# A change to a kernel

A Trainium2 kernel in raw Bass. Each change is traced through the code before it is run; then its result is given, and at the end why.

## The inputs

The reference program's inputs, by name, type and shape:

~~~text
x: float32 [3125, 64]
src: int32 [100000]
dst: int32 [100000]
edge_attr_32: float32 [100000, 32]
edge_attr_64: float32 [100000, 64]
L0_gnn_W1: float32 [5, 64, 128]
L0_gnn_b1: float32 [5, 128]
L0_gnn_W2: float32 [5, 128, 64]
L0_gnn_b2: float32 [5, 64]
L0_gnn_We1: float32 [5, 32, 64]
L0_gnn_be1: float32 [5, 64]
L0_gnn_We2: float32 [5, 64, 64]
L0_gnn_be2: float32 [5, 64]
L0_gnn_res_w: float32 [5]
L0_gnn_dot_scale: float32 [5]
L0_gnn_ln_g: float32 [5, 64]
L0_gnn_ln_b: float32 [5, 64]
L1_gnn_weight: float32 [64, 64]
L1_gnn_bias: float32 [64]
L2_gnn_l1_wq: float32 [64, 128]
L2_gnn_l1_bq: float32 [128]
L2_gnn_l1_wk: float32 [64, 128]
L2_gnn_l1_bk: float32 [128]
L2_gnn_l1_wv: float32 [64, 128]
L2_gnn_l1_bv: float32 [128]
L2_gnn_l1_ws: float32 [64, 64]
L2_gnn_l1_bs: float32 [64]
L2_gnn_l2_wq: float32 [64, 128]
L2_gnn_l2_bq: float32 [128]
L2_gnn_l2_wk: float32 [64, 128]
L2_gnn_l2_bk: float32 [128]
L2_gnn_l2_wv: float32 [64, 128]
L2_gnn_l2_bv: float32 [128]
L2_gnn_l2_ws: float32 [64, 64]
L2_gnn_l2_bs: float32 [64]
~~~

## The kernel

This version passes the check below. Parts that the changes do not touch are left out, as marked.

~~~python
from contextlib import ExitStack
import concourse.bass as bass
from concourse import mybir
ALU = mybir.AluOpType
ACT = mybir.ActivationFunctionType
F32 = mybir.dt.float32
BF16 = mybir.dt.bfloat16
I32 = mybir.dt.int32
U32 = mybir.dt.uint32
U16 = mybir.dt.uint16
U8 = mybir.dt.uint8
F8 = mybir.dt.float8e4
AX_X = mybir.AxisListType.X
P = 128
N = 3125
D = 64
E = 100000
DA = 32
LAYERS = 5
# ... lines 20 to 23 left out
EP = 125
ET = E // EP
GT = 8
QUAD = 4
# ... lines 28 to 33 left out
IDS = D + LAYERS * D
ROW = IDS + 2
# ... lines 36 to 42 left out
JB = 4
IB = ET // JB
CC = 20
NCHUNK = IB // CC
CS = 8
SR = 4
QT = IB // CS
QN = JB * QT
PL = -(-LAYERS // 2)
KEEPS = 5
# ... lines 53 to 57 left out
G_LAG, S_LAG = 1, 5
# ... lines 59 to 71 left out
class Chain:
    def __init__(self, eng, sem, base=0):
        self.eng, self.sem, self.base, self.n = eng, sem, base, 0
    def __call__(self, ins):
        self.n += 1
        ins.then_inc(self.sem, 1)
        self.eng.wait_ge(self.sem, self.base + self.n)
def graph_kernel(nc, x_in, src_in, dst_in, a32_in, a64_in, w1_in, b1_in, w2_in, b2_in, we1_in, be1_in,
                 we2_in, be2_in, resw_in, dots_in, lng_in, lnb_in, gw_in, gb_in, conv_in, out):
    with ExitStack() as ctx:
        def sb(name, shape, dt=F32):
            return ctx.enter_context(nc.sbuf_tensor(name, shape, dt))
        def sem(name):
            return ctx.enter_context(nc.semaphore(name))
# ... lines 86 to 98 left out
        onesb = sb("onesb", [P, P], BF16)
# ... lines 100 to 114 left out
        step2 = sb("step2", [P, 3])
# ... lines 116 to 118 left out
        ps = ctx.enter_context(nc.psum_tensor("ps", [P, 4096], F32))
        def carver(at=0):
            at = [at]
            def carve(*shape, dt=F32):
# ... lines 123 to 125 left out
                words = -(-n * {F32: 4, I32: 4, U32: 4, BF16: 2, U16: 2, U8: 1}[dt] // 4)
                v = big[:, at[0]:at[0] + words]
                at[0] += words
                assert at[0] <= BIG, (at[0], BIG)
                if dt != F32:
                    v = v.bitcast(dt)
                if len(shape) == 2:
                    v = v.rearrange("p (a b) -> p a b", a=shape[0])
                if len(shape) == 3:
                    v = v.rearrange("p (a b c) -> p a b c", a=shape[0], b=shape[1])
                return v
            carve.at = at
            return carve
        carve = carver()
        valid = carve(TILES, dt=BF16)
        b_base = carve.at[0]
        src_i = carve(ET, dt=I32)
        dst_i = carve(ET, dt=I32)
        tmp_i = carve(ET, dt=I32)
        after = carver(b_base)
        we1 = after(PL, P)
# ... lines 147 to 155 stand in the diff
        key = carve(ET)
        blk = carve(ET)
        cnt = carve(IB, W)
        shared = carve.at[0]
        ohv = [carve(JB * CC, 32, dt=BF16) for _ in range(2)]
        ohw = [carve(JB * CC, W + 1, dt=BF16) for _ in range(2)]
        carve = carver(shared)
        keyb = carve(2, CS * EP)
        blkb = carve(2, CS * EP, dt=BF16)
        lhot = carve(2, CS * EP + 4, dt=BF16)
        tabh = carve(IB + 1, 2, W, dt=BF16)
        keyS = carve(len(KEYS), EP)
        blkS = carve(len(KEYS), EP + 1, dt=BF16)
        stage = carve(SR, CS, ROW)
        attr = carve(SR, CS, DA)
        sidx = carve(SR, CS, dt=U32)
        late = carve.at[0]
        slotf = carve(ET)
        rank = carve(ET)
        first = carve(ET)
        junk = carve(TILES)
        junk2 = carve(CS, 2 * W)
        tmpk = carve(TILES)
        assert carve.at[0] - late >= (IB + 1) * W
# ... lines 180 to 206 left out
        assert 3 * TILES <= 5 * CS * EP
# ... lines 208 to 212 left out
        assert under.at[0] <= cnt_base + IB * W
# ... lines 214 to 227 left out
        assert carve.at[0] <= BIG - TILES // 2
# ... lines 229 to 235 left out
        c_base = carve.at[0]
# ... lines 237 to 249 left out
        assert carve.at[0] <= BIG - TILES // 2
# ... lines 251 to 257 left out
        assert carve.at[0] <= BIG - TILES // 2
# ... lines 259 to 275 left out
        assert carve.at[0] <= BIG - TILES // 2
        def bank(b, n=1):
            return ps[:, b * 512:(b + n) * 512]
        pacc = bank(0, 4)
        pA, pB, pC, pD = bank(4), bank(5), bank(6), bank(7)
# ... lines 281 to 283 left out
        ended = sem("ended")
        const_ready = sem("const_ready")
        p_chain = sem("p_chain")
        v_chain = sem("v_chain")
        x_loaded = sem("x_loaded")
        ids_loaded = sem("ids_loaded")
        tail_zeroed = sem("tail_zeroed")
        keys_ready = sem("keys_ready")
        key_turned = sem("key_turned")
        key_kept = sem("key_kept")
        key_stored = sem("key_stored")
        hots_made = sem("hots_made")
        counted = sem("counted")
        count_kept = sem("count_kept")
        sum_made = sem("sum_made")
        crossed = sem("crossed")
        key_loaded = [sem(f"key_loaded{r}") for r in range(2)]
        lhot_made = sem("lhot_made")
        looked = sem("looked")
        ranked = sem("ranked")
        slot_ready = sem("slot_ready")
# ... lines 305 to 312 stand in the diff
        e_biased = sem("e_biased")
        e_act = sem("e_act")
        e_down = sem("e_down")
        e_kept = sem("e_kept")
        stage_ready = sem("stage_ready")
        rows_sent = [sem(f"rows_sent{r}") for r in range(SR)]
        acc_ready = sem("acc_ready")
        acc_summed = sem("acc_summed")
        acc_read = sem("acc_read")
        row_loaded = [sem(f"row_loaded{r}") for r in range(RING)]
        row_pooled = [sem(f"row_pooled{r}") for r in range(RING)]
        cmat_zeroed = sem("cmat_zeroed")
        ids_masked = sem("ids_masked")
        hots_ready = sem("hots_ready")
        half_done = sem("half_done")
        dst_stored = [sem(f"dst_stored{r}") for r in range(2)]
        ohs_kept = sem("ohs_kept")
        dq_kept = sem("dq_kept")
        unpacked_stored = [sem(f"unpacked_stored{r}") for r in range(2)]
        c_added = [sem(f"c_added{m}") for m in range(GT)]
        total_made = sem("total_made")
# ... lines 334 to 404 left out
        def barrier(eng, name):
            eng.drain().then_inc(ended, 1)
            eng.wait_ge(ended, 5 * (PHASES.index(name) + 1))
        PE, DVE, SP = mybir.EngineType.PE, mybir.EngineType.DVE, mybir.EngineType.SP
# ... lines 409 to 419 left out
        def row_of(v, w):
            return v.rearrange("(o f) -> o f", o=1).to_broadcast([P, w])
        def over(v, n):
            return v.unsqueeze(2).to_broadcast([v.shape[0], v.shape[1], n])
        def each(v, n):
            return v.unsqueeze(1).to_broadcast([v.shape[0], n, v.shape[1]])
# ... lines 426 to 451 left out
        def past(i, k):
            return not isinstance(i, int) or i >= k
        def chunk(t, j, k):
            return t + (j + k) // JB, (j + k) % JB
# ... lines 456 to 463 left out
        def load_ids(eng, v, r, lo, hi, landed):
            for j in range(lo, hi):
                eng.dma_start(rowst[:, r, j, :], rows[bass.ds(v[r * (hi - lo) + j - lo], P), IDS:ROW]).then_inc(landed[r], 16)
        def halves(v, top):
            return [y.with_bounds(min_val=0, max_val=top) for x in v for y in (x & 0xFFFF, x >> 16)]
        def blocks(engine, at):
            _, v = nc.values_load_multi_w_load_instructions(
                pairs[0:1, :, :].rearrange("o a b -> o (a b)")[0:1, bass.ds(at * (GT // 2), GT)], engines=(engine,),
# ... lines 472 to 479 left out
        def bucket_of(engine, at):
            _, v = nc.values_load_multi_w_load_instructions(
                bucket[0:1, bass.ds(at * (GT // 2), GT)], engines=(engine,), min_val=0,
                max_val=((W * W - 1) << 16) + W * W - 1, skip_runtime_bounds_check_because=CLAMPED)
            return halves(v, W * W - 1)
        @block.sync
        def _(sp):
            sp.dma_start(src_i[0:EP, :], src_in.rearrange("(p t) -> p t", p=EP)).then_inc(ids_loaded, 16)
            sp.dma_start(dst_i[0:EP, :], dst_in.rearrange("(p t) -> p t", p=EP)).then_inc(ids_loaded, 16)
            a64_v = a64_in.rearrange("(p t) f -> p t f", p=EP)
            a32_v = a32_in.rearrange("(p t) f -> p t f", p=EP)
            def load_stage(t, j):
                tiles = bass.ds(j * IB + t * CS, CS)
                sp.dma_start(stage[0:EP, j, :, 0:D], a64_v[:, tiles, :]).then_inc(stage_loaded[j], 16)
                sp.dma_start(attr[0:EP, j, :, :], a32_v[:, tiles, :]).then_inc(stage_loaded[j], 16)
            for j in range(JB):
                load_stage(0, j)
            sp.wait_ge(const_ready, 1)
            sp.dma_start(rows[E:ROWS, :], zrow[0:P, :]).then_inc(tail_zeroed, 16)
            sp.wait_ge(keys_ready, 1)
            flat1 = we1.rearrange("p a b -> p (a b)")
            for c in range(4):
                sp.dma_start(flat1[c * DA:(c + 1) * DA, 0:LAYERS * D].rearrange("p (l f) -> p l f", l=LAYERS),
                             we1_in.rearrange("l a b -> a l b")).then_inc(edge_weights, 16)
            for l in range(LAYERS):
# ... lines 505 to 511 stand in the diff
                sp.dma_start(blkT[a:b, :], blkS[0:b - a, k, 0:EP]).then_inc(key_stored, 16)
            sp.wait_ge(key_stored, 32 * len(KEYS))
            sp.wait_ge(counted, NCHUNK)
            keyT_v = keyT.rearrange("(q c) p -> q (c p)", c=CS)
            blkT_v = blkT.rearrange("(q c) p -> q (c p)", c=CS)
            def load_keys(t, j):
                r = j % 2
                own = bass.ds(j * QT + t, 1)
                sp.dma_start(keyb[0:EP, r, :], keyT_v[own, :].to_broadcast([EP, CS * EP])).then_inc(key_loaded[r], 16)
                sp.dma_start(blkb[:, r, :], blkT_v[own, :].to_broadcast([P, CS * EP])).then_inc(key_loaded[r], 16)
            load_keys(0, 0)
            load_keys(0, 1)
            def feed(t, j):
                i = t * JB + j
                if not past(i, QN - 2):
                    sp.wait_ge(ranked, i + 1)
                    hold(sp)
                    load_keys(*chunk(t, j, 2))
                if past(i, 1) and not past(i, QN - 3):
                    sp.wait_ge(rows_sent[(j - 1) % JB], (t + (j - 1) // JB) * (16 * CS) + 16 * CS)
                    hold(sp)
                    load_stage(*chunk(t, j, 3))
            def feed_more(t, j):
# ... lines 535 to 537 left out
                load_keys(*chunk(t, j, 2))
                sp.wait_ge(rows_sent[(j - 1) % JB], (t + (j - 1) // JB) * (16 * CS) + 16 * CS)
                hold(sp)
                load_stage(*chunk(t, j, 3))
            for j in range(JB):
                feed(0, j)
            with sp.Fori(1, QT - 1) as t:
                for j in range(JB):
                    feed_more(t, j)
            for j in range(JB):
                feed(QT - 1, j)
            for j in range(JB):
                sp.wait_ge(rows_sent[j], QT * 16 * CS)
# ... lines 551 to 619 left out
            with sp.Fori(0, LAYERS) as l:
# ... lines 621 to 628 left out
                for k, v in enumerate((resw_in, dots_in)):
                    sp.dma_start(cols[:, 2 + k:3 + k], layer(v).rearrange("(o u) -> o u", u=1).to_broadcast([P, 1])).then_inc(weights, 16)
                for k, v in enumerate((b2_in, lng_in, lnb_in)):
                    sp.dma_start(rowb[:, k, :], layer(v).to_broadcast([P, D])).then_inc(weights, 16)
# ... lines 633 to 660 left out
            load_pass(LAYERS * NG, slice(0, D))
# ... lines 662 to 666 left out
        def _(pool):
            chain = Chain(pool, p_chain)
            pool.memset(zerob[:, :], 0.0)
            pool.memset(onesb[:, :], 1.0)
# ... lines 671 to 687 left out
            pool.drain().then_inc(const_ready, 1)
            with pool.Fori(0, QT) as t:
                for j in range(JB):
# ... lines 691 to 693 left out
                    for c in range(CS):
                        pool.indirect_dma_start(
                            out=rows[:, :], out_offset=bass.IndirectOffsetOnAxis(ap=sidx[0:EP, j, c:c + 1], axis=0),
                            in_=stage[0:EP, j, c, :], in_offset=None).then_inc(rows_sent[j], 16)
# ... lines 698 to 700 left out
            def mask_ids(t, r):
# ... lines 702 to 704 left out
                if past(i, 2):
# ... lines 706 to 708 left out
                pool.tensor_tensor(dstl[:, span], rowst[:, r, :, 1], valid[:, span], ALU.mult)
                for k in range(2):
                    last = pool.tensor_tensor(idm[:, r % 2, k * GT:(k + 1) * GT], rowst[:, r, :, k], valid[:, span], ALU.mult)
# ... lines 712 to 732 left out
            pool.drain().then_inc(const_ready, 1)
# ... lines 734 to 749 left out
                edges(l * NG, bass.ds(l * D + D, D))
            barrier(pool, "L0")
            for name in PHASES[3:]:
                barrier(pool, name)
            edges(LAYERS * NG, slice(0, D))
        @block.scalar
        def _(act):
            for k, (a, b) in enumerate(KEYS):
                act.wait_ge(key_turned, 2 * k + 1)
                act.copy(keyS[0:b - a, k, :], pC[0:b - a, 0:EP]).then_inc(key_kept, 1)
                act.wait_ge(key_turned, 2 * k + 2)
                act.copy(blkS[0:b - a, k, 0:EP], pD[0:b - a, 0:EP]).then_inc(key_kept, 1)
            for s in range(NCHUNK):
                act.wait_ge(counted, s + 1)
                act.copy(cnt[:, s * CC:(s + 1) * CC, :], pAB[s % 2][:, 0:CC * W].rearrange("p (c w) -> p c w", c=CC)).then_inc(count_kept, 1)
            act.wait_ge(edge_weights, 16 * EDGE_DMAS)
            ups = ps[:, 0:2048].rearrange("p (b f) -> p b f", b=4)
            def bias(t, j, p):
                at = (t * JB + j) * 3 + p
                n = P if p < 2 else D
                act.wait_ge(e_up, at + 1)
# ... lines 771 to 787 stand in the diff
                i = t * JB + j
                act.wait_ge(attr_turned, i + 1)
                if past(i, 2):
                    act.wait_ge(e_up, i * 3 - 3)
# ... lines 792 to 813 stand in the diff
                i = t * U + r
                if past(i, 2):
                    act.wait_ge(unpacked_stored[r % 2], t * 32 + 16 * (r // 2))
                for h in range(2):
                    act.wait_ge(half_done, i * 2 + (h + 1))
                    hold(act)
                    for k in range(2):
                        at = h * 2 + k
                        act.activation(ohsT[:, r % 2, at * 512:(at + 1) * 512].bitcast(F8), bank(at), ACT.Copy, saturate=False,
                                       accum_out=dqr[:, r * 4 + at:r * 4 + at + 1]).then_inc(ohs_kept, 1)
                if r == U - 1:
                    act.wait_ge(ohs_kept, i * 4 + 4)
                    act.copy(dq.rearrange("p q k -> p (q k)")[:, bass.ds(t * (4 * U), 4 * U)], dqr).then_inc(dq_kept, 1)
                    act.wait_ge(dq_kept, t + 1)
            def more_ids(t, r, v):
                act.wait_ge(ids_masked, t * U + (r + 1))
                hold(act)
                load_ids(act, v, r, *ACT_SHARE, row_loaded)
            v = starts(SCALAR, 0, *ACT_SHARE)
            for r in range(RING):
                load_ids(act, v, r, *ACT_SHARE, row_loaded)
# ... lines 835 to 855 left out
            def copy_turned(first):
                for k, (a, b) in enumerate(CHUNKS):
                    act.wait_ge(n_turned, first + (k + 1))
                    act.copy(xT[:, a * P:b * P], pT[k % 2][0:D, 0:(b - a) * P]).then_inc(n_copied, 1)
            def table_parts(nth, all_ready):
                act.wait_ge(tab_ready, all_ready)
                act.copy(tabp[0], tab).then_inc(tab_hi, 1)
                act.wait_ge(tab_res, nth + 1)
                act.copy(tabp[1], tres).then_inc(tab_mid, 1)
            def upper(s, base, positive):
                if s.lag(2).live():
# ... lines 867 to 872 left out
                    else:
                        act.copy(parts[:, g.r, 0, :], msg[:, g.r % 2, :]).then_inc(hi_ready, 1)
            def middle(s, base):
                if s.live(3):
                    g = s.lag(3)
                    act.wait_ge(res_ready, base + g.i + 1)
                    act.copy(parts[:, g.r, 1, :], res[:, g.r % 2, :]).then_inc(mid_ready, 1)
# ... lines 880 to 910 left out
            def find_over(w, c):
# ... lines 912 to 914 left out
                span = slice(c * CW, (c + 1) * CW)
                act.activation(over_full[w % 2][:, span], craw[w % RAW][:, span], ACT.Relu, bias=step2[:, 2:3]).then_inc(over_made, 1)
            def log_counts(w, c):
# ... lines 918 to 920 left out
                span = slice(c * CW, (c + 1) * CW)
                act.activation(lnc[w % 2][:, span], cfull[w % 2][:, span], ACT.Ln, scale=2.0, bias=tiny[:, 0:1]).then_inc(ln_made, 1)
            def keep_counts(w, k):
                tau = w * TURNS + k
                if k % 2 == 0:
# ... lines 926 to 929 left out
                    act.copy(ct[:, tau % CTS, 0:n], bank(tau % 4)[:, 0:n]).then_inc(ct_kept_a, 1)
# ... lines 931 to 944 left out
            for n in range(2):
# ... lines 946 to 953 left out
                def exps(w, h):
                    at = n * W + w
                    act.wait_ge(bias_ready, at + 1)
                    act.activation(sm[:, w % 2, h, :], sm[:, w % 2, h, :], ACT.Exp, bias=nbias[:, w % 2, h:h + 1],
                                   accum_out=den[:, w % 2, h:h + 1]).then_inc(exp_made, 1)
                def keep_turned(w, slot):
                    tau = (n * W + w) * SLOTS + slot
                    if tau % 2:
# ... lines 962 to 966 left out
                        act.copy(pt[:, tau % 4, 0:cols_n], bank(4 + tau % 2)[:, 0:cols_n]).then_inc(p_kept_a, 1)
# ... lines 968 to 977 left out
            edge_pass(LAYERS * NG, True, slice(0, D))
            root(LAYERS + 4)
        @block.tensor
        def _(pe):
            pe.wait_ge(const_ready, 1)
            pe.wait_ge(keys_ready, 1)
            for k, (a, b) in enumerate(KEYS):
                for m, (src, to) in enumerate(((key, pC), (blk, pD))):
                    if k:
                        pe.wait_ge(key_kept, 2 * k - 1 + m)
                    pe.transpose(to[0:b - a, 0:EP], src[0:EP, a:b], ident[0:EP, 0:EP]).then_inc(key_turned, 1)
            for s in range(NCHUNK):
                pe.wait_ge(hots_made, s + 1)
                if s >= 2:
                    pe.wait_ge(count_kept, s - 1)
                for j in range(JB):
                    for c in range(CC):
                        last = pe.matmul(pAB[s % 2][32 * j:32 * j + 32, c * W:(c + 1) * W], ohv[s % 2][0:EP, j * CC + c, :],
                                         ohw[s % 2][0:EP, j * CC + c, 0:W], start=True, stop=True)
                last.then_inc(counted, 1)
            pe.wait_ge(sum_made, 1)
            pe.wait_ge(key_kept, 2 * len(KEYS))
            pe.matmul(pC[:, 0:W], sumj, csum, start=True, stop=True)
            pe.matmul(pC[:, 32:32 + W], prej, csum, start=True, stop=True).then_inc(crossed, 1)
# ... lines 1002 to 1008 stand in the diff
                if past(i, 1):
                    pe.wait_ge(attr_kept, i)
                own = attr[0:EP, j, :, :].rearrange("p c f -> p (c f)")
                for k in range(2):
                    last = pe.transpose(bank(7)[:, k * EP:(k + 1) * EP], own[:, k * P:(k + 1) * P], ident[0:EP, 0:EP])
                last.then_inc(attr_turned, 1)
            def look_up(t, j):
                i = t * JB + j
                pe.wait_ge(lhot_made, i + 1)
                if past(i, 1):
                    pe.wait_ge(slot_ready, i)
                for c in range(CS):
                    last = pe.matmul(bank(6)[:, c * 2 * W:(c + 1) * 2 * W], lhot[:, j % 2, c * EP:c * EP + P],
                                     tabh.rearrange("p i k w -> p (i k w)")[:, bass.ds(t * (CS * 2 * W) + c * 2 * W, 2 * W)], start=True, stop=True)
                last.then_inc(looked, 1)
            def edge_up(t, j, p):
                at = (t * JB + j) * 3 + p
                n = P if p < 2 else D
                if past(at, 1):
                    pe.wait_ge(e_biased, at)
                for c in range(4):
                    last = pe.matmul(bank(c)[0:n, 0:2 * EP], we1[c * DA:(c + 1) * DA, p, 0:n], attT[c * DA:(c + 1) * DA, j % 2, :],
                                     start=True, stop=True)
                last.then_inc(e_up, 1)
            def edge_down(t, j, p):
                i = t * JB + j
                n = P if p < 2 else D
                for h in range(2 if p < 2 else 1):
                    m = 2 * p + h
                    if past(i, 1) or m >= 2:
                        pe.wait_ge(e_kept, i * KEEPS + (0, -1, 1, 2, 3)[m])
# ... lines 1040 to 1052 stand in the diff
                look_up(t, j)
                i = t * JB + j
                pe.wait_ge(attr_kept, i + 1)
                edge_up(t, j, 0)
                if past(i, 1):
                    edge_down(*chunk(t, j, -1), 2)
                edge_up(t, j, 1)
                edge_down(t, j, 0)
                edge_up(t, j, 2)
                edge_down(t, j, 1)
            for j in range(JB):
                sort_step(0, j)
            with pe.Fori(1, QT) as t:
                for j in range(JB):
                    sort_step(t, j)
            edge_down(QT - 1, JB - 1, 2)
            pe.wait_ge(acc_ready, 1)
            for k, (src, at) in enumerate(((acc3[1], 0), (acc3[2], 3), (acc3[0], 0), (acc4, 3))):
                if k >= 2:
                    pe.wait_ge(acc_read, k - 1)
                for c in range(3):
                    a, b = c * 512, min((c + 1) * 512, TILES)
                    last = pe.matmul(bank(at + c)[:, 0:b - a], ones, src[:, a:b], start=True, stop=True)
                last.then_inc(acc_summed, 1)
            barrier(pe, "sorted")
            def count_group(t, r):
                i = t * U + r
                for h in range(2):
                    pe.wait_ge(hots_ready, i * 2 + (h + 1))
                    if past(i, 1):
                        pe.wait_ge(ohs_kept, i * 4 + (2 * h - 2))
                        pe.wait_ge(c_added[4 * h + 3], i)
                    for j in range(4):
                        m = 4 * h + j
                        for k in range(2):
                            pe.matmul(bank(2 * h + k)[:, j * P:(j + 1) * P], ohS[:, r % 2, m, k * P:(k + 1) * P], identb[:, :], start=True, stop=True)
                        last = pe.matmul(bank(4 + 2 * h + j // 2)[:, j % 2 * 2 * P:(j % 2 + 1) * 2 * P], ohD[:, r % 2, m, :], ohS[:, r % 2, m, :], start=True, stop=True)
# ... lines 1090 to 1097 left out
            pe.matmul(bank(0)[:, 0:W], onesf, degin[:, :], start=True, stop=True).then_inc(total_made, 1)
# ... lines 1099 to 1107 left out
            def open_sums():
                for b in range(4):
                    pe.matmul(bank(b), zerob[:, :], zerob[:, 0:1].to_broadcast([P, 512]), start=True, stop=False, skip_group_check=True)
# ... lines 1111 to 1116 left out
            def gather(g, j):
                q = j // QUAD
                for k in range(2):
                    at = ((q * 2 + k) * QUAD + j % QUAD) * P
                    for c in range(3):
                        last = pe.matmul(pG[g.r][:, j * D:(j + 1) * D], ohsR[:, g.r, at:at + P].bitcast(F8),
# ... lines 1123 to 1129 left out
            def scatter(g, j, w):
                for c in range(3):
                    last = pe.matmul(pacc[:, bass.ds(w[j], D)], hot[:, g.r, j * P:(j + 1) * P], parts[:, g.r, c, j * D:(j + 1) * D],
                                     start=False, stop=False, skip_group_check=True)
                return last
            def turn_over(s, w, base, nth):
                to, of = s.lag(S_LAG), s.lag(G_LAG)
                if s.live(S_LAG):
                    scatter_ready(to, base, nth)
                if s.live(G_LAG):
                    gather_ready(of, base, nth)
                for j in range(GT):
                    if s.live(G_LAG):
                        got = gather(of, j)
                    if s.live(S_LAG):
                        put = scatter(to, j, w)
                if s.live(G_LAG):
                    got.then_inc(gathered, 1)
                if s.live(S_LAG):
                    put.then_inc(scattered, 1)
            with pe.Fori(0, LAYERS) as l:
# ... lines 1151 to 1178 left out
                pe.drain().then_inc(summed, 1)
            barrier(pe, "L0")
            def plain_pass(base, nth):
# ... lines 1182 to 1187 left out
                pe.drain().then_inc(summed, 1)
# ... lines 1189 to 1205 left out
            def turn_counts(w, k):
# ... lines 1207 to 1211 left out
                for a, v in enumerate(range(4 * k, min(4 * k + 4, W))):
                    last = pe.transpose(bank(tau % 4)[:, a * P:(a + 1) * P], cfull[w % 2][:, v * P:(v + 1) * P], ident[:, :])
                last.then_inc(ct_turned, 1)
            def sum_rows(w, k):
# ... lines 1216 to 1219 left out
                for a, v in enumerate(range(4 * k, min(4 * k + 4, W))):
                    last = pe.matmul(bank(4 + w % 2)[:, 0:D], ct[:, tau % CTS, a * P:(a + 1) * P], hsrc[:, v, :], start=(v == 0), stop=(v == W - 1))
                last.then_inc(ct_used, 1)
                if k == TURNS - 1:
                    pe.nop(nofuse=True)
                    pe.drain().then_inc(row_summed, 1)
# ... lines 1226 to 1233 left out
            for n in range(2):
# ... lines 1235 to 1247 left out
                def scores(w, c, h):
# ... lines 1249 to 1252 left out
                    pe.matmul(bank(sigma % 4)[:, 0:b - a], qT[h * D:(h + 1) * D, w * P:(w + 1) * P], kT[h * D:(h + 1) * D, a:b],
                              start=True, stop=True).then_inc(s_made, 1)
                def turn_p(w, slot):
# ... lines 1256 to 1260 left out
                    for i, v in enumerate(range(4 * b, min(4 * b + 4, W))):
                        last = pe.transpose(bank(4 + tau % 2)[:, i * P:(i + 1) * P], sm[:, w % 2, h, v * P:(v + 1) * P], ident[:, :])
                    last.then_inc(p_turned, 1)
                def weigh(w, slot):
# ... lines 1265 to 1270 left out
                    for i, v in enumerate(range(4 * b, min(4 * b + 4, W))):
                        last = pe.matmul(bank(6 + h)[:, 0:D], pt[:, tau % 4, i * P:(i + 1) * P], vN[:, v, h * D:(h + 1) * D],
                                         start=(v == 0), stop=(v == W - 1))
                    last.then_inc(pt_used, 1)
                    if b == len(SC) - 1:
                        pe.drain().then_inc(o_made, 1)
# ... lines 1277 to 1292 left out
        def _(dve):
            chain = Chain(dve, v_chain)
# ... lines 1295 to 1302 left out
            dve.scalar_tensor_tensor(key[0:EP, :], kv[0:EP, :], 32.0, kw[0:EP, :], ALU.mult, ALU.add)
# ... lines 1304 to 1306 left out
            dve.drain().then_inc(keys_ready, 1)
            kv_v = kv.rearrange("p (j i) -> p j i", j=JB)
            kw_v = kw.rearrange("p (j i) -> p j i", j=JB)
            for s in range(NCHUNK):
                if s >= 2:
                    dve.wait_ge(counted, s - 1)
                for j in range(JB):
                    cut = slice(s * CC, (s + 1) * CC)
                    dve.tensor_tensor(ohv[s % 2][0:EP, j * CC:(j + 1) * CC, :], each(fjv[0:EP, 1, 0:32], CC),
                                      over(kv_v[0:EP, j, cut], 32), ALU.is_equal)
                    last = dve.tensor_tensor(ohw[s % 2][0:EP, j * CC:(j + 1) * CC, 0:W], each(wid[0:EP, 0:W], CC),
# ... lines 1318 to 1325 left out
            chain(dve.tensor_tensor(prej, prej, sumj, ALU.mult))
            chain(dve.tensor_scalar(vtri, fjv[:, 1, :], pjv[:, 1:2], pjv[:, 2:3], ALU.is_gt, ALU.mult))
            for k in range(2):
                dve.tensor_scalar(step2[:, k:k + 1], iotap[:, :], k + 1.0, -1.0, ALU.is_ge, ALU.mult)
            dve.memset(tiny[:, :], TINY)
            dve.memset(step2[:, 2:3], 1.0 - FULL)
            dve.wait_ge(count_kept, NCHUNK)
            chain(dve.tensor_reduce(csum, cnt.rearrange("p i w -> p w i"), AX_X, ALU.add))
            dve.drain().then_inc(sum_made, 1)
# ... lines 1335 to 1340 left out
            for k in range(2):
                chain(dve.tensor_tensor_scan(cum[:, k, :], nn[:, k, :], zrow[:, 0:W], 0.0, ALU.add, ALU.add))
            more, whole = init[:, 0:1], nn_i[:, 0:1]
            chain(dve.tensor_scalar(more, cum[:, 1, W - 1:W], float(QUAD - 1), None, ALU.add))
            chain(dve.tensor_copy(whole, more))
            chain(dve.tensor_scalar(whole, whole, QUAD.bit_length() - 1, None, ALU.logical_shift_right))
            chain(dve.tensor_scalar(whole, whole, QUAD.bit_length() - 1, None, ALU.logical_shift_left))
            chain(dve.tensor_copy(more, whole))
            chain(dve.tensor_tensor(more, more, cum[:, 1, W - 1:W], ALU.subtract))
            chain(dve.tensor_tensor(nn[:, 1, W - 1:W], nn[:, 1, W - 1:W], more, ALU.add))
            chain(dve.tensor_tensor(cum[:, 1, W - 1:W], cum[:, 1, W - 1:W], more, ALU.add))
            dve.drain().then_inc(sum_made, 1)
            dve.wait_ge(crossed, 2)
            for k in range(2):
                chain(dve.tensor_tensor(exc[:, k, :], cum[:, k, :], nn[:, k, :], ALU.subtract))
                chain(dve.tensor_scalar(exc[:, k, :], exc[:, k, :], pD[:, k:k + 1], None, ALU.add))
            chain(dve.tensor_tensor(init, exc[:, 0, :], pC[:, 32:32 + W], ALU.add))
            dve.tensor_copy(tabT[:, 0, :], init)
            for w in range(W):
                last = dve.tensor_tensor_scan(tabT[:, 1:IB + 1, w], cnt[:, :, w], zrow[:, 0:IB], init[:, w:w + 1], ALU.add, ALU.add)
            chain(last)
            chain(dve.tensor_copy(tabh[:, :, 0, :], tabT))
# ... lines 1363 to 1378 stand in the diff
                n = P if p < 2 else D
                dve.wait_ge(e_biased, at + 1)
                if past(at, 2):
# ... lines 1382 to 1387 stand in the diff
                base = j * IB + t * CS
                dve.wait_ge(key_loaded[r], t * 64 + (j // 2 * 32 + 32))
                if past(i, 2):
                    dve.wait_ge(looked, i - 1)
                dve.tensor_scalar(lhot[:, r, 0:CS * EP], blkb[:, r, :], iotap[:, 0:1], None, ALU.is_equal).then_inc(lhot_made, 1)
                if past(i, 1):
                    dve.wait_ge(slot_chain, i)
                for c in range(CS):
                    last = dve.scalar_tensor_tensor(junk[0:EP, c * EP:(c + 1) * EP], keyb[0:EP, r, c * EP:(c + 1) * EP], key[0:EP, bass.ds(base + c, 1)],
# ... lines 1397 to 1417 stand in the diff
            chain(dve.tensor_tensor(e28[:, 0, 0:W], exc[:, 1, :], nn[:, 1, :], ALU.add))
            chain(dve.scalar_tensor_tensor(e28[:, 1, 0:W], nn[:, 1, :], float(P), nn[:, 0, :], ALU.mult, ALU.subtract))
            chain(dve.tensor_copy(e28[:, 2, 0:W], exc[:, 1, :]))
            chain(dve.tensor_copy(e28[:, 3, 0:W], nn[:, 0, :]))
            for j in range(JB):
                last = dve.tensor_copy(e7[32 * j:32 * j + 32, :, :],
                                       e28[32 * j:32 * j + 32, :, :].rearrange("p k (a j) -> p k a j", j=JB)[:, :, :, j])
            chain(last)
            for k in range(3):
                last = dve.memset(acc3[k], 0.0)
            chain(last)
            for a in range(W7):
                chain(dve.scalar_tensor_tensor(acc3[0], gio, e7[:, 0, a:a + 1], acc3[0], ALU.is_ge, ALU.add))
                for k in (1, 2):
                    chain(dve.tensor_scalar(tmpk, gio, e7[:, 2 * (k - 1), a:a + 1], e7[:, 2 * k - 1, a:a + 1], ALU.is_ge, ALU.mult))
                    chain(dve.tensor_tensor(acc3[k], acc3[k], tmpk, ALU.add))
            chain(dve.tensor_scalar(acc4, gio, e7[:, 0, W7 - 1:W7], None, ALU.is_ge))
            chain(dve.tensor_scalar(tmpk, gio, float(P), None, ALU.mult))
            dve.drain().then_inc(acc_ready, 1)
            sums0, sums3 = ps[:, 0:TILES], ps[:, 3 * 512:3 * 512 + TILES]
            dve.wait_ge(acc_summed, 1)
            chain(dve.tensor_tensor(oft, tmpk, sums0, ALU.subtract))
            dve.drain().then_inc(acc_read, 1)
            chain(dve.tensor_scalar(oft, oft, float(E), None, ALU.min))
            tiles = oft[0:1, :].rearrange("o (g k) -> o g k", k=GT)
            for lo, hi in (SP_SHARE, POOL_SHARE, ACT_SHARE):
                last = dve.tensor_copy(offs[0:1, lo * NG:hi * NG].rearrange("o (g k) -> o g k", k=hi - lo), tiles[:, :, lo:hi])
# ... lines 1445 to 1447 left out
            dve.drain().then_inc(acc_read, 1)
# ... lines 1449 to 1451 left out
            chain(dve.scalar_tensor_tensor(oft, tmpk, -float(W), sums0, ALU.mult, ALU.add))
# ... lines 1453 to 1458 left out
            chain(dve.tensor_scalar(tmpk[0:1, :], tmpk[0:1, :], 2.0, None, ALU.mult))
            chain(dve.scalar_tensor_tensor(tmpk[0:1, :], oft[0:1, :], float(W), tmpk[0:1, :], ALU.mult, ALU.add))
            chain(dve.tensor_copy(kc_i, tmpk[0:1, :]))
            chain(dve.tensor_scalar(vtab[0:1, :], kv_i.rearrange("o (q k) -> o q k", k=QUAD)[:, :, 0], 6 * D, None, ALU.mult))
            def two_in_one(to, of, shift):
                of = of.rearrange("o (a b) -> o a b", b=2)
                chain(dve.tensor_scalar(to, of[:, :, 0], shift, None, ALU.logical_shift_left))
                chain(dve.tensor_scalar(of[:, :, 1], of[:, :, 1], shift + 16, None, ALU.logical_shift_left))
                chain(dve.tensor_tensor(to, to, of[:, :, 1], ALU.bitwise_or))
# ... lines 1468 to 1475 left out
            def one_hots(t, r, m):
                i = t * U + r
                if m == 0:
                    dve.wait_ge(ids_masked, i + 1)
                    if past(i, 2):
                        dve.wait_ge(half_done, i * 2 - 2)
                    if past(i, 2):
# ... lines 1483 to 1488 left out
            def count_tiles(t, r):
# ... lines 1490 to 1493 left out
                for m in range(GT):
# ... lines 1495 to 1497 left out
                    if past(i, 1) or m:
                        dve.wait_ge(c_added[(m - 1) % GT], i + (1 if m else 0))
                    dve.tensor_tensor(own, own, bank(4 + m // 2)[:, m % 2 * 2 * P:(m % 2 + 1) * 2 * P], ALU.add).then_inc(c_added[m], 1)
                    if not past(i, NG - 1) or not isinstance(i, int):
                        one_hots(*chunk(t, r, 1), m)
# ... lines 1503 to 1513 left out
            dve.drain().then_inc(cmat_ready, 1)
            chain(dve.tensor_reduce(degin[:, 0:ROWSUMS], cmat[:, 0:ROWSUMS * NP].rearrange("p (w f) -> p w f", w=ROWSUMS), AX_X, ALU.add))
            dve.wait_ge(rows_counted, W - ROWSUMS)
            dve.drain().then_inc(deg_ready, 1)
            dve.wait_ge(dq_kept, TRIPS)
            for v in range(W):
                chain(dve.scalar_tensor_tensor(dqj, vq[:, :], float(v // 2), dq[:, :, v % 2], ALU.is_equal, ALU.mult, accum_out=deg[:, 0, v:v + 1]))
            dve.wait_ge(total_made, 1)
            chain(dve.tensor_reduce(total[:, 0:1], bank(0)[:, 0:W], AX_X, ALU.add))
            chain(dve.tensor_scalar(excess[:, 0:1], total[:, 0:1], -1.0, float(E), ALU.mult, ALU.add))
            chain(dve.tensor_scalar(total, degin[:, :], FULL, excess[:, 0:1], ALU.is_ge, ALU.mult))
            chain(dve.tensor_tensor(deg[:, 1, :], degin[:, :], total, ALU.add))
            chain(dve.tensor_scalar(deg[:, :, :], deg[:, :, :], 1.0, None, ALU.max))
            dve.drain().then_inc(deg_ready, 1)
# ... lines 1528 to 1533 left out
            def norm(ch, to, affine, nth):
                ch(dve.tensor_reduce(st[:, 0, :], t1, AX_X, ALU.add))
                ch(dve.tensor_scalar(st[:, 1, :], st[:, 0, :], 1.0 / D, None, ALU.mult))
                ch(dve.tensor_tensor(t1, t1, over(st[:, 1, :], D), ALU.subtract))
                ch(dve.tensor_tensor(t2, t1, t1, ALU.mult))
                ch(dve.tensor_reduce(st[:, 2, :], t2, AX_X, ALU.add))
                dve.tensor_scalar(st[:, 3, :], st[:, 2, :], 1.0 / D, LN_EPS, ALU.mult, ALU.add).then_inc(var_ready, 1)
                dve.wait_ge(root_ready, nth)
                ch(dve.reciprocal(st[:, 5, :], st[:, 4, :]))
                ch(dve.tensor_tensor(to, t1, over(st[:, 5, :], D), ALU.mult))
                if affine:
                    ch(dve.tensor_tensor(to, to, each(rowb[:, 1, :], W), ALU.mult))
                    ch(dve.tensor_tensor(to, to, each(rowb[:, 2, :], W), ALU.add))
# ... lines 1547 to 1553 left out
            def remake(s, base):
                if s.live(2):
# ... lines 1556 to 1559 left out
                    dve.tensor_tensor(hot[:, g.r, KEEP * P:].rearrange("p (a b) -> p a b", a=MADE), each(iota1b[:, 0:P], MADE),
# ... lines 1561 to 1573 left out
            def message(s, base, kind, nth):
                if s.live(2):
# ... lines 1576 to 1579 left out
                    got = pG[g.r][:, :]
                    if kind == "edge":
                        dve.wait_ge(edge_loaded[g.r], (nth * TRIPS + g.t) * HARD + HARD)
                        dve.wait_ge(edge_pooled[g.r], (nth * TRIPS + g.t) * SOFT + SOFT)
                        dve.tensor_tensor(msg[:, g.r % 2, :], got, edge[:, g.r, :, :].rearrange("p c f -> p (c f)"), ALU.mult).then_inc(m_ready, 1)
                    else:
                        dve.wait_ge(edge_loaded[g.r], (nth * TRIPS + g.t) * HARD + HARD)
                        dve.wait_ge(edge_pooled[g.r], (nth * TRIPS + g.t) * SOFT + SOFT)
                        dve.tensor_tensor(msg[:, g.r % 2, :], got, edge[:, g.r, :, :].rearrange("p c f -> p (c f)"), ALU.add).then_inc(m_ready, 1)
# ... lines 1589 to 1604 left out
            dve.drain().then_inc(x_ready, 1)
            dve.drain().then_inc(w_free, 1)
            END = 11
            with dve.Fori(0, LAYERS) as l:
                dve.wait_ge(weights, l * (16 * WEIGHT_DMAS) + 16 * WEIGHT_DMAS)
                def node_act(k):
# ... lines 1611 to 1614 left out
                    dve.scalar_tensor_tensor(hidn[:, k % 2, 0:n], hbn[:, k % 2, 0:n], 0.1, hbn[:, k % 2, 0:n], ALU.mult, ALU.max).then_inc(n_act, 1)
                node_act(0)
                for k, (a, b) in enumerate(CHUNKS):
# ... lines 1618 to 1620 left out
                    dve.tensor_tensor(tab[:, a:b, :], pAB[k % 2][:, 0:(b - a) * D].rearrange("p (w f) -> p w f", w=b - a),
                                      each(rowb[:, 0, :], b - a), ALU.add).then_inc(tab_ready, 1)
# ... lines 1623 to 1630 left out
                lc = Chain(dve, l_chain, l * END)
                lc(dve.tensor_tensor(scale[:, :], cols[:, 2:3], cols[:, 3:4], ALU.mult))
                dve.wait_ge(summed, l + 1)
                lc(dve.scalar_tensor_tensor(flat(t1), sums, scale[:, 0:1], flat(x), ALU.mult, ALU.add))
# ... lines 1635 to 1637 left out
                dve.drain().then_inc(x_ready, 1)
                dve.drain().then_inc(w_free, 1)
# ... lines 1640 to 1650 left out
            chain(dve.tensor_tensor(t2, x, over(deg[:, 0, :], D), ALU.mult))
            dve.drain().then_inc(x_ready, 1)
# ... lines 1653 to 1655 left out
            def add_over(w, c):
# ... lines 1657 to 1660 left out
                span = slice(c * CW, (c + 1) * CW)
                dve.scalar_tensor_tensor(cfull[w % 2][:, span], over_full[w % 2][:, span], excess[:, 0:1], craw[w % RAW][:, span], ALU.mult, ALU.add).then_inc(cfull_made, 1)
            def keep_counts(w, k):
                tau = w * TURNS + k
                if k % 2:
# ... lines 1666 to 1669 left out
                    dve.tensor_copy(ct[:, tau % CTS, 0:n], bank(tau % 4)[:, 0:n]).then_inc(ct_kept_v, 1)
            def make_mask(w, c):
                dve.wait_ge(ln_made, w * CUTS + c + 1)
                span = slice(c * CW, (c + 1) * CW)
                dve.scalar_tensor_tensor(lnc[w % 2][:, span], lnc[w % 2][:, span], STEEP, lnc[w % 2][:, span], ALU.mult, ALU.min).then_inc(mask_done, 1)
            def take_row(w):
                dve.wait_ge(row_summed, w + 1)
                dve.tensor_scalar(t1[:, w, :], bank(4 + w % 2)[:, 0:D], deg[:, 1, w:w + 1], None, ALU.mult).then_inc(row_taken, 1)
# ... lines 1678 to 1692 left out
            chain(dve.tensor_tensor(t1, t1, each(rowb[:, 0, :], W), ALU.add))
# ... lines 1694 to 1696 left out
            for n in range(2):
# ... lines 1698 to 1706 left out
                dve.drain().then_inc(qkv_ready, 1)
                def take_scores(w, c, h):
# ... lines 1709 to 1715 left out
                    dve.tensor_tensor_reduce(out=sm[:, w % 2, h, a:b], in0=bank(sigma % 4)[:, 0:b - a], in1=mask[w % 2][:, a:b],
                                             scale=1.0, scalar=FAR, op0=ALU.add, op1=ALU.max,
                                             accum_out=smx[:, w % 2, h, c:c + 1]).then_inc(s_taken, 1)
                def take_max(w):
# ... lines 1720 to 1722 left out
                    dve.tensor_scalar(nbias[:, w % 2, :], mxg[:, w % 2, :], -1e20, -1.0, ALU.max, ALU.mult).then_inc(bias_ready, 1)
                def keep_turned(w, slot):
                    tau = (n * W + w) * SLOTS + slot
                    if tau % 2 == 0:
# ... lines 1727 to 1731 left out
                        dve.tensor_copy(pt[:, tau % 4, 0:cols_n], bank(4 + tau % 2)[:, 0:cols_n]).then_inc(p_kept_v, 1)
                yc = Chain(dve, o_chain, n * W * 4)
                def join(w, h):
                    omega = (n * W + w) * 2 + h
                    if h == 0:
# ... lines 1737 to 1739 left out
                        yc(dve.tensor_scalar(rden[:, w % 2, :], rden[:, w % 2, :], 1.0 / HEADS, None, ALU.mult))
                    dve.wait_ge(o_made, omega + 1)
                    if h == 0:
                        yc(dve.scalar_tensor_tensor(yt, bank(6)[:, 0:D], rden[:, w % 2, 0:1], skip[:, w, :], ALU.mult, ALU.add))
                        dve.drain().then_inc(o_used, 1)
                    else:
                        dve.scalar_tensor_tensor(x0[:, w, :], bank(7)[:, 0:D], rden[:, w % 2, 1:2], yt, ALU.mult, ALU.add).then_inc(o_used, 1)
# ... lines 1747 to 1766 left out
            dve.drain().then_inc(tab_ready, 1)
# ... lines 1768 to 1773 left out
            dve.drain().then_inc(final_ready, 1)
# ... lines 1775 to 1793 left out
~~~

## The check

Each version is built for the chip and then run in the instruction-level simulator with its race detector on. The run must end, and the outputs must be finite and agree with the reference within bounds. A version can fail by a data race, a semaphore race, a deadlock, NaN or inf, wrong values, a read of memory that it has not written, or a refusal by the build. The simulator fills memory that was never written with NaN and refuses most reads of bytes that still belong to an earlier tile. The race detector takes semaphore waits and drains, with what follows from them, as order. Queue order serves between TensorE's matmuls and transposes, except in the row-tile case below; on another engine it does not order a compute instruction's write after an earlier compute instruction's read, whatever the distance. It also counts as data races, when nothing orders them, two engines on one PSUM bank and 32-partition quadrant, reads included; two matmuls from different row tiles of one tiling mode into one bank and quadrant; and two Pool instructions in which different Q7 cores both read or both write the same 16 partitions, the cores being counted from each operand's start partition. A wait on an engine's compute instruction covers its earlier compute instructions. Most reads of SBUF or PSUM bytes last written under another tensor's name are refused, padding included.

## Change 1, to the kernel above

~~~diff
--- before.py
+++ after.py
@@ -147,9 +147,6 @@
         we2 = after(PL, P)
         be1 = after(PL)
         be2r = after(LAYERS * D)
-        be2h = after(LAYERS * D, dt=BF16)
-        be2v = after(LAYERS * D)
-        be2p = after(PL, 4 * P, dt=BF16)
         ids = carve(ET, 2)
         kv = carve(ET)
         kw = carve(ET)
@@ -305,8 +302,6 @@
         slot_chain = sem("slot_chain")
         stage_loaded = [sem(f"stage_loaded{r}") for r in range(SR)]
         edge_weights = sem("edge_weights")
-        be2_chain = sem("be2_chain")
-        be2_ready = sem("be2_ready")
         attr_turned = sem("attr_turned")
         attr_kept = sem("attr_kept")
         e_up = sem("e_up")
@@ -505,7 +500,7 @@
                 half = slice((l % 2) * D, (l % 2 + 1) * D)
                 sp.dma_start(we2[half, l // 2, half], we2_in[l]).then_inc(edge_weights, 16)
                 sp.dma_start(be1[half, l // 2:l // 2 + 1], be1_in[l].rearrange("(a u) -> a u", u=1)).then_inc(edge_weights, 16)
-            sp.dma_start(be2r[0:3, :], be2_in.rearrange("(o l) f -> o (l f)", o=1).to_broadcast([3, LAYERS * D])).then_inc(edge_weights, 16)
+            sp.dma_start(be2r, be2_in.rearrange("(o l) f -> o (l f)", o=1).to_broadcast([P, LAYERS * D])).then_inc(edge_weights, 16)
             for k, (a, b) in enumerate(KEYS):
                 sp.wait_ge(key_kept, 2 * k + 2)
                 sp.dma_start(keyT[a:b, :], keyS[0:b - a, k, :]).then_inc(key_stored, 16)
@@ -771,17 +766,10 @@
                 if past(at, 2):
                     act.wait_ge(e_act, at - 1)
                 act.activation(hb[0:n, (j + p) % 2, :, :], ups[0:n, :, 0:2 * EP], ACT.Identity, bias=be1[0:n, p:p + 1]).then_inc(e_biased, 1)
-            def keep_edges(t, j, m):
-                act.wait_ge(e_down, (t * JB + j) * KEEPS + m + 1)
-                got = bank(4 + m % 2)[0:EP, :]
-                if m < 4:
-                    to = stage[0:EP, j, 4 * (m % 2):4 * (m % 2) + 4, D + (m // 2) * P:D + (m // 2 + 1) * P]
-                    act.copy(to, got.rearrange("p (a f) -> p a f", a=4)).then_inc(e_kept, 1)
-                else:
-                    act.copy(stage[0:EP, j, :, D + 2 * P:IDS], got.rearrange("p (a f) -> p a f", a=CS)).then_inc(e_kept, 1)
             def stage_ids(t, j):
                 tiles = bass.ds(j * IB + t * CS, CS)
                 act.wait_ge(slot_ready, t * JB + (j + 1))
+                act.wait_ge(e_kept, (t * JB + j) * KEEPS + KEEPS)
                 act.copy(sidx[0:EP, j, :], slotf[0:EP, tiles])
                 act.copy(stage[0:EP, j, :, IDS:ROW], ids[0:EP, tiles, :]).then_inc(stage_ready, 1)
             def fill(t, j):
@@ -792,22 +780,16 @@
                 act.copy(attT[:, j % 2, :], bank(7)[:, 0:2 * EP]).then_inc(attr_kept, 1)
                 bias(t, j, 0)
                 if past(i, 1):
-                    keep_edges(*chunk(t, j, -1), 4)
                     stage_ids(*chunk(t, j, -1))
                 if past(i, JB):
                     act.wait_ge(rows_sent[j], t * (16 * CS))
                 bias(t, j, 1)
-                keep_edges(t, j, 0)
-                keep_edges(t, j, 1)
                 bias(t, j, 2)
-                keep_edges(t, j, 2)
-                keep_edges(t, j, 3)
             for j in range(JB):
                 fill(0, j)
             with act.Fori(1, QT) as t:
                 for j in range(JB):
                     fill(t, j)
-            keep_edges(QT - 1, JB - 1, 4)
             stage_ids(QT - 1, JB - 1)
             barrier(act, "sorted")
             def keep(t, r):
@@ -1002,7 +984,6 @@
             pe.wait_ge(sum_made, 2)
             pe.matmul(pD[:, 0:2], vtri, cum[:, :, W - 1], start=True, stop=True).then_inc(crossed, 1)
             pe.wait_ge(edge_weights, 16 * EDGE_DMAS)
-            pe.wait_ge(be2_ready, 1)
             def turn_attr(t, j):
                 i = t * JB + j
                 pe.wait_ge(stage_loaded[j], t * 32 + 32)
@@ -1040,13 +1021,12 @@
                     to = bank(4 + h)[0:EP, :]
                     for _ in range(12 if m == j == 0 else 1):
                         pe.matmul(bank(4 + h), zerob[:, :], each(iota1b[:, 0:P], 4), start=True, stop=True)
-                    pe.matmul(to, onesb[:, 0:EP], be2p[:, p, :], start=True, stop=False, skip_group_check=True)
                     if h == 0:
                         pe.wait_ge(e_act, i * 3 + p + 1)
                     tiles = [(h, c) for c in range(4)] if p < 2 else [(k, c) for k in range(2) for c in range(4)]
                     for a, (k, c) in enumerate(tiles):
                         last = pe.matmul(to[:, a * n:(a + 1) * n], hid[0:n, (j + p) % 2, c, k * EP:(k + 1) * EP], we2[0:n, p, 0:n],
-                                         start=False, stop=True, skip_group_check=True)
+                                         start=True, stop=True)
                     last.then_inc(e_down, 1)
             def sort_step(t, j):
                 turn_attr(t, j)
@@ -1363,16 +1343,6 @@
             chain(dve.tensor_tensor(tabh[:, :, 1, :], tabT, tabh[:, :, 0, :], ALU.subtract))
             chain(dve.memset(lhot[:, :, CS * EP:], 0.0))
             dve.wait_ge(edge_weights, 16 * EDGE_DMAS)
-            bc = Chain(dve, be2_chain)
-            bc(dve.tensor_copy(be2h[0:3, :], be2r[0:3, :]))
-            bc(dve.scalar_tensor_tensor(be2v[0:3, :], be2h[0:3, :], step2[0:3, 0:1], be2r[0:3, :], ALU.mult, ALU.add))
-            bc(dve.tensor_copy(be2h[0:3, :], be2v[0:3, :]))
-            bc(dve.scalar_tensor_tensor(be2r[0:3, :], be2h[0:3, :], step2[0:3, 1:2], be2v[0:3, :], ALU.mult, ALU.add))
-            bc(dve.memset(be2p[:, :, :], 0.0))
-            for p in range(PL):
-                n = P if p < 2 else D
-                last = dve.tensor_copy(be2p[0:3, p, :].rearrange("p (a f) -> p a f", f=n), each(be2r[0:3, p * P:p * P + n], 4 * P // n))
-            last.then_inc(be2_ready, 1)
             def leaky(t, j, p):
                 i = t * JB + j
                 at = i * 3 + p
@@ -1382,6 +1352,16 @@
                     dve.wait_ge(e_down, i * KEEPS + (-1, 0, 2)[p])
                 k = (j + p) % 2
                 dve.scalar_tensor_tensor(hid[0:n, k, :, :], hb[0:n, k, :, :], 0.1, hb[0:n, k, :, :], ALU.mult, ALU.max).then_inc(e_act, 1)
+            def keep_edges(t, j, m):
+                i = t * JB + j
+                dve.wait_ge(e_down, i * KEEPS + m + 1)
+                if m == 0 and past(i, JB):
+                    dve.wait_ge(rows_sent[j], t * (16 * CS))
+                n, a = (P, 4) if m < 4 else (D, CS)
+                tiles = slice(4 * (m % 2), 4 * (m % 2) + 4) if m < 4 else slice(0, CS)
+                at = m // 2 * P
+                dve.tensor_tensor(stage[0:EP, j, tiles, D + at:D + at + n], bank(4 + m % 2)[0:EP, :].rearrange("p (a f) -> p a f", a=a),
+                                  each(be2r[0:EP, at:at + n], a), ALU.add).then_inc(e_kept, 1)
             def find_slots(t, j):
                 i = t * JB + j
                 r = j % 2
@@ -1397,21 +1377,28 @@
                                                     tri[0:EP, 0:EP], ALU.is_equal, ALU.mult, accum_out=rank[0:EP, bass.ds(base + c, 1)])
                 last.then_inc(ranked, 1)
                 leaky(t, j, 0)
+                if past(i, 1):
+                    keep_edges(*chunk(t, j, -1), 4)
                 dve.wait_ge(looked, i + 1)
                 for c in range(CS):
                     last = dve.scalar_tensor_tensor(junk2[0:EP, c, :], wid[0:EP, :], kw[0:EP, bass.ds(base + c, 1)],
                                                     bank(6)[0:EP, c * 2 * W:(c + 1) * 2 * W], ALU.is_equal, ALU.mult, accum_out=first[0:EP, bass.ds(base + c, 1)])
                 last.then_inc(slot_chain, 1)
                 leaky(t, j, 1)
+                keep_edges(t, j, 0)
+                keep_edges(t, j, 1)
                 dve.wait_ge(slot_chain, i + 1)
                 tiles = bass.ds(base, CS)
                 dve.tensor_tensor(slotf[0:EP, tiles], rank[0:EP, tiles], first[0:EP, tiles], ALU.add).then_inc(slot_ready, 1)
                 leaky(t, j, 2)
+                keep_edges(t, j, 2)
+                keep_edges(t, j, 3)
             for j in range(JB):
                 find_slots(0, j)
             with dve.Fori(1, QT) as t:
                 for j in range(JB):
                     find_slots(t, j)
+            keep_edges(QT - 1, JB - 1, 4)
             dve.wait_ge(e_kept, QN * KEEPS)
             chain(dve.memset(e28[:, :, :], 0.0))
             chain(dve.memset(e28[:, 0, :], 1e9))
~~~

### Trace

1. The diff by hunk.
   - Carver: `be2h`, `be2v`, `be2p` go; `be2r` stays at its offset.
   - Semaphores: `be2_chain`, `be2_ready` go.
   - SP: `be2r` is loaded on 128 partitions instead of 3, still one DMA on `edge_weights`.
   - ACT: `keep_edges` goes; `stage_ids` gains an `e_kept` wait; `fill` and the tail lose their keeps.
   - PE head: `pe.wait_ge(be2_ready, 1)` goes.
   - PE `edge_down`: the bias matmul goes; the weight matmuls become `start=True`.
   - DVE head: the split of be2 and its increment go.
   - DVE: a new `keep_edges` reads banks 4 and 5 and `be2r`, writes `stage`, increments `e_kept`; calls stand in `find_slots` and after the loop.

2. Carver and load. In words from `b_base`: we1 384, we2 384, be1 3, so `be2r` is 771 to 1091, over the end of `src_i` and the start of `dst_i`. The rows from 3 up are newly written. SP issues the load after `sp.wait_ge(keys_ready, 1)`, which a DVE drain raises. DVE waits `edge_weights` for all `EDGE_DMAS` before its first keep, and the DMA count is unchanged. Other readers of those id rows, if any, are in left-out lines. On the printed lines the bytes are written before they are read.

3. Operands of the new add. For m=0..3: out is `stage[0:125, j, 4 tiles, 128]`, in0 is the bank as 4x128, in1 is `each(be2r[0:125, at:at+128], 4)`. For m=4: n=64, a=8, at=256, out columns 320 to 384, which ends at IDS=384. Shapes match. One input is PSUM and one SBUF; the Trainium skill's PSUM page allows VectorE at most one tensor input from PSUM. Legal, and the bias columns follow layer order.

4. `edge_down` with `start=True`. Does the second matmul's start spoil the first's columns? By the PSUM page `first_mm` clears bits of the bank, not data, and nothing accumulates afterwards. Columns a*n to (a+1)*n are disjoint, 4x128 or 8x64. The values are whole products, with the bias added later by DVE.

5. Do the new waits cycle? Group i:
   - DVE `leaky(i,0)` needs `e_biased` 3i+1. ACT's `bias(i,0)` needs `e_up` 3i+1, which PE gives after `lhot_made` i+1, already raised.
   - DVE keep (i-1, 4) needs `e_down` 5i. PE gives it after `edge_up(i,0)`, with `e_kept` 5i-2 and `e_act` 3i met.
   - ACT `stage_ids(i-1)` needs `e_kept` 5i, which that keep gives; `bias(i,0)` is already issued.
   - `leaky(i,1)` needs ACT `bias(i,1)`, free after that. Keeps 0 and 1 need `e_down` 5i+1 and 5i+2; PE's waits are `e_kept` 5i and 5i-1, both met.
   - `leaky(i,2)` needs `e_biased` 3i+3 and `e_down` 5i+2, met. Keeps 2 and 3 need 5i+3 and 5i+4; PE waits 5i+1, 5i+2, met.
   
   For i=0 the keep of the previous group is skipped. For i=99 the tail keep needs `e_down` 500, where PE's last `edge_down` waits `e_kept` 498. The cycle does not arise.

6. `stage` ordering. DVE keeps raise `e_kept`; ACT waits 5i+5 before `stage_ready`, so the scatter DMA sees the columns. For slot reuse, m=0 waits `rows_sent[j]` >= 128t before the first write of group i; keeps 1 to 4 follow on the same engine after that wait. At t=1, j=0 this is 128, the eight sends of group 0. Ordered.

7. After the loop, `dve.wait_ge(e_kept, QN * KEEPS)` is now DVE's own count, 500. Did the old ACT increment cover ACT accesses that now float? The old increment followed `bias(99,2)` and preceded `stage_ids(99)`. `leaky(99,2)` waits `e_biased` 300, which covers the same ACT work. PE is covered by `e_down` 500. Nothing is lost here.

8. Removed waits. On PE, `be2_ready` was raised by DVE's last copy before the loop, so it ordered PE after every DVE instruction ahead of it. Which of those touch what PE writes next? The list:
   - `tabh` and the `lhot` tail: `look_up` waits `lhot_made` i+1 from DVE, so these stay covered.
   - The PSUM reads in `exc` and `init`: `dve.wait_ge(crossed, 2)`, then for k=0,1 `dve.tensor_scalar(exc[:, k, :], exc[:, k, :], pD[:, k:k + 1], ...)`, then a read of `pC[:, 32:32 + W]`.
   
   `pA, pB, pC, pD = bank(4), bank(5), bank(6), bank(7)`, so these are banks 7 and 6.

9. What PE writes into bank 7 next. After the `pD` matmul with its `crossed` increment to 2, PE now has only `pe.wait_ge(edge_weights, 16 * EDGE_DMAS)` and then `sort_step(0, 0)`, whose first call is `turn_attr(0, 0)`. That waits `stage_loaded[0]` >= 32; `past(0, 1)` is false, so `attr_kept` is not waited. Then `pe.transpose(bank(7)[:, k * EP:(k + 1) * EP], ...)` writes columns 0 to 250 of bank 7, columns 0 and 1 among them.

10. Does anything else order this after DVE's reads? `stage_loaded[0]` comes from loads SP issued at its start. `edge_weights` comes from DMAs issued after `keys_ready`, which DVE raised before the counting loop. PE's last DVE wait is `sum_made` 2, raised before DVE waits `crossed` 2. The DVE reads start only on the same matmul that PE's transposes directly follow. `lhot_made` and `slot_ready` are waited in `look_up`, which comes after `turn_attr`. No path exists.

11. Consequence. DVE has chained operations with two `pD` reads behind `crossed` 2, while PE may transpose at once. The transposes may overwrite the bucket offsets in bank 7 before they are read, and PE and DVE share the bank and quadrants; the PSUM page calls such an overlap a collision. ACT's `attT` copy from bank 7, waiting only `attr_turned` 1, is equally unordered with those DVE reads. Bank 6 keeps its cover through `lhot_made` 1.

12. Weighing. Operands, wait counts and stage hand-offs hold. The one fault is the removed `be2_ready` wait, which also held `turn_attr(0, 0)` behind DVE's reads of `pD`. The missing order exists on every schedule, before the sort loop's first edge product. Wrong offsets could follow, but the race should be reported first. The forecast is a data race on PSUM bank 7.

Verdict before the run: it fails with a data race (chance of passing: 4 in 100).

### Result

The version failed with a data race.

~~~text
PsumBankConflict: PSUM bank conflict (core 0): DVE READ(ps) and the earlier PE WRITE(ps) both use PSUM bank 7, partitions 0-31, and nothing orders them: the earlier instruction is PE instruction #819 and engine DVE is only synchronized with PE instructions through #817.
Prior Instruction I-7447 :  PE Matmult out=[dt.float32@ps_set+3709:[[4096, 128], [1, 125]]] in=[dt.float32@ident_set:[[128, 125], [1, 125]], dt.float32@big_set+35601:[[46976, 125], [1, 128]]] start_tensor_calc=True stop_tensor_calc=True is_transpose=True tile_size=(128, 128) tile_position=(0, 0)  update:S[attr_turned]++1
Current Instruction I-23027 : DVE TensorScalarPtr wait:S[v_chain]>=34 out=[dt.float32@big_set+42865:[[46976, 128], [1, 25]]] in=[dt.float32@big_set+42865:[[46976, 128], [1, 25]], dt.float32@ps_set+3584:[[4096, 128], [1, 1]]] op0=AluOpType.add reverse0=False op1=AluOpType.bypass reverse1=False apply_transpose=False is_tensor_scalar_addr=False is_scalar_tensor_tensor=False is_tensor_tensor_scan=False negate_second_output=False  update:S[v_chain]++1
~~~

## Trying a fix

Steps 8 to 11 found this fault. The PE write at ps offset 3709 is `turn_attr(0, 0)`'s second transpose, #819; the DVE read at 3584 is `pD` column 0. DVE knows PE only through #817. PE must wait for an increment after those reads: `lhot_made` 1.

~~~diff
--- before.py
+++ after.py
@@ -985,4 +985,5 @@
             pe.matmul(pD[:, 0:2], vtri, cum[:, :, W - 1], start=True, stop=True).then_inc(crossed, 1)
             pe.wait_ge(edge_weights, 16 * EDGE_DMAS)
+            pe.wait_ge(lhot_made, 1)
             def turn_attr(t, j):
                 i = t * JB + j
~~~

The first `lhot_made` increment follows every DVE instruction that `be2_ready` covered, so PE's transposes and ACT's copy come after the `pD` reads. It needs `key_loaded` from SP, whose PE counts are already raised, and nothing from the sort loop, so no cycle arises. No count changes. What remains is a hidden fault, such as a left-out reader of the id bytes under the wider `be2r` load; that seems unlikely. Chance of passing: 90 in 100.

The patched version passed the check.

The run confirms that the wait on `lhot_made` cures the fault in the simulator; the patched version was not run on a chip. It adds more order than needed: `turn_attr(0, 0)` now also waits behind the first key loads and the making of `lhot`, so that overlap is given up, while the whole change stays. For the reported race PE could instead wait for the `v_chain` count that the second `pD` read raises. That variant was not run, and it also rests on where `attT` lies, which is in left-out lines: ACT may then write `attT` before DVE's later preparation is done.

## Why change 1 failed

The check counts two engines on one PSUM bank and 32-partition quadrant as a race, even where their columns differ. In the kernel before the change, `pe.wait_ge(be2_ready, 1)` held PE until DVE's last be2 copy, hence past DVE's reads of `pD`.

A chip could be harmed too: the Trainium skill's PSUM page says two engines on one bank and quadrant at once raise `PSUM_COLLISION` and colliding reads mostly return wrong data, and overwritten offsets would give wrong slots.

The trace in hindsight. Steps 8 to 10 decided it: the list of what `be2_ready` had covered, then bank 7, then the absence of any other path. Step 2 rested partly on left-out lines for other readers of the id rows. The patched version keeps the new `keep_edges`, `be2r` load and `start=True` products, so the simulator accepts what steps 2 to 7 argued. The `attT` copy that step 11 adds as unordered is ordered by the same patch, since `attr_turned` now follows PE's wait for `lhot_made` 1.

To carry over. When a block and its ready semaphore are removed, list every earlier access that the wait also ordered, and check it against what the waiting engine, and the engines that follow it, read or write next. For PSUM, compare banks and quadrants under all their names (`pD` is `bank(7)`).
